# A change to a kernel

A Trainium2 kernel in raw Bass. Each change is traced through the code before it is run; then its result is given, and at the end why.

## The inputs

From the reference program:

~~~python
kernel_name = 'mk_recurrent_d2_jaxref_r8_8e7c6c'
~~~

The reference program's inputs, by name, type and shape:

~~~text
L0_attn_x: float32 [1, 2048, 128]
L0_attn_Wq: float32 [128, 128]
L0_attn_bq: float32 [128]
L0_attn_Wk: float32 [128, 128]
L0_attn_bk: float32 [128]
L0_attn_Wv: float32 [128, 128]
L0_attn_bv: float32 [128]
L0_ffn_Wqkv: float32 [384, 128]
L0_ffn_bqkv: float32 [384]
L0_ffn_Wo: float32 [128, 128]
L0_ffn_bo: float32 [128]
L0_ffn_g1: float32 [128]
L0_ffn_be1: float32 [128]
L0_ffn_g2: float32 [128]
L0_ffn_be2: float32 [128]
L0_ffn_Wg: float32 [8, 128]
L0_ffn_W1: float32 [8, 128, 512]
L0_ffn_b1: float32 [8, 512]
L0_ffn_W2: float32 [8, 512, 128]
L0_ffn_b2: float32 [8, 128]
L1_attn_W_qkv: float32 [128, 384]
L1_attn_W_out: float32 [128, 128]
L1_ffn_g1: float32 [128]
L1_ffn_g2: float32 [128]
L1_ffn_Wq: float32 [128, 128]
L1_ffn_Wkc: float32 [32, 128]
L1_ffn_Wvc: float32 [32, 128]
L1_ffn_Wo: float32 [128, 128]
L1_ffn_Wr: float32 [8, 128]
L1_ffn_expert_bias: float32 [8]
L1_ffn_sW1: float32 [128, 128]
L1_ffn_sW2: float32 [128, 128]
L1_ffn_sW3: float32 [128, 128]
L1_ffn_eW1: float32 [8, 128, 128]
L1_ffn_eW2: float32 [8, 128, 128]
L1_ffn_eW3: float32 [8, 128, 128]
~~~

## The kernel

This version passes the check below. Parts that the changes do not touch are left out, as marked.

~~~python
import math
from contextlib import ExitStack
import concourse.bass as bass
from concourse import mybir
P = 128
T = 2048
NT = T // P
D = 128
F32 = mybir.dt.float32
F32R = mybir.dt.float32r
BF16 = mybir.dt.bfloat16
I32 = mybir.dt.int32
# ... lines 13 to 15 left out
AX = mybir.AxisListType
# ... lines 17 to 23 left out
CS = 64
NC = T // CS
H1 = 16
D1 = D // H1
VZ = 6 * D1
GC = NC // 4
HG = 4
# ... lines 31 to 73 left out
EARLY = 9
TG = 4
NG = NT // TG
class Region:
# ... lines 78 to 81 left out
    def take(self, *shape):
# ... lines 83 to 91 left out
        return a.rearrange(f"p ({' '.join(names)}) -> p {' '.join(names)}", **dict(zip(names, shape)))
class Link:
    def __init__(self, engine, sem):
        self.engine, self.sem, self.n = engine, sem, 0
# ... lines 96 to 109 left out
def over_tiles(tile):
    for i in range(NT):
        tile(i, i % 2, first=i == 0, more=i + 1 < NT)
# ... lines 113 to 125 left out
def cuts(sizes):
    at, found = 0, []
    for n in sizes:
        found.append((at, at + n))
        at += n
    return found
def bass_recurrent_two_layers(nc, A, out):
    with ExitStack() as ctx:
        def sb(name, shape, dt=F32):
            return ctx.enter_context(nc.sbuf_tensor(name, shape, dt))
        def sem(name):
            return ctx.enter_context(nc.semaphore(name))
        ps = ctx.enter_context(nc.psum_tensor("ps", [P, 8, 512], F32))
        slots_in = nc.dram_tensor("slots_in", [WINDOWS * P, D], F32, kind="Internal").ap()
        slots_out = nc.dram_tensor("slots_out", [WINDOWS * P, D], F32, kind="Internal").ap()
        chunk_sums = nc.dram_tensor("chunk_sums", [NC, 2 * D], F32, kind="Internal").ap()
# ... lines 142 to 162 left out
        before = sb("before", [P, P])
        causal = sb("causal", [P, P])
        zeros = sb("zeros", [P, D])
        amask = sb("amask", [P, CS])
        mask4 = sb("mask4", [P, HG])
        ident_b = sb("ident_b", [P, P], BF16)
        amask_b = sb("amask_b", [P, CS], BF16)
# ... lines 170 to 220 left out
        each_group = [slice(TG * g, TG * (g + 1)) for g in range(NG)]
        region.reset()
        sm = region.take(2, H1, CS)
        p1T = region.take(H1 // 2, P)
        q1T = region.take(T)
# ... lines 226 to 228 left out
        k4 = region.take(2, GC, HG, CS)
# ... lines 230 to 232 left out
        mx1 = region.take(2, H1)
# ... lines 234 to 276 left out
        halves = [slice(NT - TG, NT - TG // 2), slice(NT - TG // 2, NT)]
# ... lines 278 to 280 left out
        s_x = [sem(f"s_x{g}") for g in range(NG)]
        s_w0 = sem("s_w0"); s_rows0 = sem("s_rows0"); s_wexp = sem("s_wexp")
        s_const = sem("s_const"); s_zero = sem("s_zero"); s_zeroed = sem("s_zeroed")
        dve_step = sem("dve_step"); pool_step = sem("pool_step"); act_step = sem("act_step")
        var_ready = [sem(f"var{n}_ready") for n in range(5)]
        rstd_ready = [sem(f"rstd{n}_ready") for n in range(5)]
        xn_ready = sem("xn_ready"); bq_ready = sem("bq_ready")
        d_filled = sem("d_filled"); d_drained = sem("d_drained")
        a_filled = sem("a_filled"); a_drained = sem("a_drained")
        logits_filled = sem("logits_filled"); y0_ready = sem("y0_ready"); yn_ready = sem("yn_ready")
        y_ready = sem("y_ready"); onehot_ready = sem("onehot_ready")
        slot_ready = sem("slot_ready"); scattered = sem("scattered"); wexp_ready = sem("wexp_ready")
        score_done = sem("score_done"); nmax_ready = sem("nmax_ready"); prob_ready = sem("prob_ready")
        xg_loaded = sem("xg_loaded"); xg_turned = sem("xg_turned"); xgT_ready = sem("xgT_ready")
        h_done = sem("h_done"); even_ready = sem("even_ready"); odd_ready = sem("odd_ready"); w1s_ready = sem("w1s_ready")
        o_done = sem("o_done"); og_ready = sem("og_ready"); og_stored = sem("og_stored")
        gathered = [sem(f"gathered{g}") for g in range(NG)]
        s_out = sem("s_out"); fin_ready = sem("fin_ready")
        s_w1 = sem("s_w1")
# ... lines 300 to 306 stand in the diff
        s1_filled = sem("s1_filled"); s1_ready = sem("s1_ready"); omT_filled = sem("omT_filled"); omT_ready = sem("omT_ready")
        mo_filled = sem("mo_filled"); x2_ready = sem("x2_ready"); nxT_filled = sem("nxT_filled"); nxT_ready = sem("nxT_ready")
        lg_filled = sem("lg_filled"); lg_ready = sem("lg_ready"); rpow_ready = sem("rpow_ready"); euler_ready = sem("euler_ready")
        nx_ready = sem("nx_ready"); wmq_ready = sem("wmq_ready"); rstdq_ready = sem("rstdq_ready"); q_high_ready = sem("q_high_ready"); q_low_ready = sem("q_low_ready")
        mx_filled = sem("mx_filled"); mx_read = sem("mx_read"); m_turned = sem("m_turned")
        tile_ready = sem("tile_ready"); q_turned = sem("q_turned"); qm_ready = sem("qm_ready")
        sum_step = sem("sum_step"); sum_ready = sem("sum_ready"); last_sum_ready = sem("last_sum_ready"); oT_ready = sem("oT_ready"); o_turned = sem("o_turned")
        mr_ready = sem("mr_ready"); st_filled = sem("st_filled"); p_whole = sem("p_whole"); round_done = sem("round_done")
        om_read = sem("om_read"); om_ready = sem("om_ready"); m_step = sem("m_step")
        eh_ready = sem("eh_ready"); el_ready = sem("el_ready"); xh_ready = sem("xh_ready"); xl_ready = sem("xl_ready")
        rx_ready = sem("rx_ready"); rexp_ready = sem("rexp_ready");
        h1_filled = sem("h1_filled"); h13_filled = sem("h13_filled"); sg_ready = sem("sg_ready"); h1T_ready = sem("h1T_ready"); e_filled = sem("e_filled")
        e_read = sem("e_read"); last_ready = sem("last_ready"); g1_ready = sem("g1_ready"); prod_ready = sem("prod_ready")
        def window_experts(engine, i):
            _, e = nc.values_load_multi_w_load_instructions(
                wexp[0:1, bass.ds(i * GROUP, GROUP)], engines=(engine,), min_val=0, max_val=E0 - 1,
                skip_runtime_bounds_check_because="wexp is a count of experts, and taken to at most E0 - 1")
            return e
        small = NT // 2
        scores_of = lambda i: ps[:, 4 + (2 * (i % 2) if i < small else 0):8, :].rearrange("p b c -> p (b c)")[:, 0:(i + 1) * P]
# ... lines 327 to 330 left out
        prob_of = lambda i: prob_flat[:, i % 4 * (T // 2):][:, 0:(i + 1) * P] if i < small else prob[:, i % 2, 0:(i + 1) * P]
        def bank(n):
            return ps[:, n, :]
        small = NT // 2
        early_order = [("mha", g) for g in range(NG)]
        early_order += [("yn", 0), ("k", 0), ("k", 1), ("turn_y", 0), ("norm", 0), ("yn", 1), ("k", 2), ("k", 3), ("turn_y", 1), ("norm", 1),
                        ("logits", 0), ("yn", 2), ("q", 0), ("q", 1), ("turn_y", 2), ("norm", 2), ("logits", 1), ("yn", 3), ("q", 2),
                        ("turn_y", 3), ("logits", 2), ("logits", 3), ("q", 3)]
        early_order += [("v", 0), ("v", 1), ("v", 2), ("router", 0), ("norm", 3), ("ranks", 0), ("v", 3), ("scores", 0), ("scores", 1)]
        for i in range(EARLY):
            if i + 2 < EARLY:
                early_order.append(("scores", i + 2))
            early_order.append(("values", i))
            if i == 0:
                early_order.append(("slots", 0))
            if i == 2:
                early_order.append(("windows", 0))
        after = {EARLY + 1: [("added", 0), ("added", 1)],
                 EARLY + 2: [("added", 2), ("added", 3)],
# ... lines 350 to 356 stand in the diff
            if i == EARLY + 4:
                late_order += [("gate", 0), ("gated", 0)]
            if i + 2 < NT:
                late_order.append(("scores", i + 2))
            late_order += after.get(i, [])
        attention_fill = {stage: NG + n for n, stage in enumerate(
            b for b in early_order + late_order if b[0] in ("values", "mha", "turn_y", "ranks"))}
        D_FILLS = dict(zip(
            ("xnT", "attention"),
            (a for a, _ in cuts([4, len(attention_fill)]))))
        A_FILLS = dict(zip(("proj", "turn"), (a for a, _ in cuts([16, sum(i // 4 + 1 for i in range(NT))]))))
        beside = {0: [("turn1", 1)], 1: [("k1", 1), ("q1", 1), ("expand", 1), ("gated", 3)],
                  2: [("v1", 1), ("turn1", 2)],
                  3: [("turn1", 3), ("qkv", 0), ("qkv", 1)], 4: [("k1", 2), ("q1", 2), ("expand", 2), ("split", 0), ("xsum", 0)],
                  5: [("qkv", 2), ("qkv", 3)], 6: [("v1", 2), ("kaT", 0), ("split", 1)], 7: [("qkv", 4), ("qkv", 5)],
                  8: [("k1", 3), ("q1", 3), ("expand", 3), ("cum", 0), ("split", 2)],
                  9: [("kaT", 1), ("qkv", 6), ("product", 0), ("product", 1)],
                  10: [("v1", 3), ("qkv", 7)],                  11: [("kaT", 2), ("cross", 0), ("product", 2), ("split", 3), ("query_tile", 0), ("query_tile", 1)],
                  12: [("cross", 1), ("query", 0), ("product", 3), ("weighted", 0)],
                  13: [("kaT", 3), ("cross", 2), ("weighted", 1), ("added1", 0)],
                  14: [("cross", 3), ("query", 1), ("weighted", 2), ("added1", 1)], 15: [("weighted", 3), ("added1", 2)]}
        chunk_order = []
# ... lines 379 to 399 stand in the diff
                chunk_order.append(("chunk_turn", i - 1))
            chunk_order += more[2:]
            if i >= NT - 1:
                chunk_order += [("max0", u) for u in FIRST_MAXIMA[i - NT + 1]]
        chunk_order.append(("chunk_out", NT - 1))
        drains = dict(turn1=1, k1=1, q1=1, v1=2, qkv=1, kaT=1, cum=1, cross=1, query=1)
        fills = [("turn1", 0), ("q1", 0), ("v1", 0)] + [b for b in chunk_order if b[0] in drains]
        fill_of = {b: n for n, b in enumerate(fills)}
        drained_before, drained_by = {}, {}
        for n, b in enumerate(fills):
            drained_before[b] = drained_by[fills[n - 1]] if n else 0
# ... lines 411 to 417 stand in the diff
        def _(sp):
            for g, r in enumerate(each_group):
                sp.dma_start(x[:, r, :], A["x"].rearrange("(t p) d -> p t d", p=P)[:, r, :]).then_inc(s_x[g], 16)
            sp.dma_start(w0[:, :], A["w0"]).then_inc(s_w0, 16)
            sp.dma_start(cols0[:, :], A["cols0"]).then_inc(s_w0, 16)
            sp.dma_start(wgT[:, :], A["wgT"]).then_inc(s_w0, 16)
            sp.dma_start(rows0[:, :], A["rows0"].partition_broadcast(P)).then_inc(s_rows0, 16)
            sp.wait_ge(s_zero, 1)
            sp.dma_start(slots_in.rearrange("(w p) d -> p w d", p=P),
                         zeros[:, :].unsqueeze(1).broadcast_to([P, WINDOWS, D])).then_inc(s_zeroed, 16)
            sp.dma_start(w1[:, :, :], A["w1"]).then_inc(s_wexp, 16)
            sp.dma_start(b1_col[:, :, :], A["b1"]).then_inc(s_wexp, 16)
            sp.dma_start(w2[:, :, :, :], A["w2"]).then_inc(s_wexp, 16)
            sp.dma_start(b2_row[:, :, :], A["b2"].partition_broadcast(P)).then_inc(s_wexp, 16)
            sp.dma_start(wl1[:, :], A["wl1"]).then_inc(s_w1, 16)
            sp.dma_start(eb_row[:, :], A["rows1"].partition_broadcast(P)).then_inc(s_w1, 16)
            sp.dma_start(g1_cols[:, :], A["g1c"]).then_inc(s_w1, 16)
            sp.dma_start(e13[:, :, :], A["e13"]).then_inc(s_w1, 16)
# ... lines 436 to 459 left out
        def _(pool):
# ... lines 461 to 524 left out
            for h in range(2):
                link.mark(pool.memset(pair_ones[CS * h:CS * (h + 1), h * D1:(h + 1) * D1], 1.0))
                link.mark(pool.memset(pair_ones[CS * h:CS * (h + 1), 4 * D1 + h * D1:4 * D1 + (h + 1) * D1], 1.0))
            link.wait()
            link.mark(pool.tensor_copy(ident_b[:, :], ident[:, :]))
            blocks = head_blocks[:, :].rearrange("p (h d) -> p h d", d=D1)
            link(pool.affine_select(out=blocks, in_=blocks, compare_op=ALU.is_ge, fill=0.0,
                                    base=0, pattern=[[-D1, H1], [0, D1]], channel_multiplier=1))
            link(pool.affine_select(out=blocks, in_=blocks, compare_op=ALU.is_ge, fill=0.0,
                                    base=D1 - 1, pattern=[[D1, H1], [0, D1]], channel_multiplier=-1))
            for c in range(2):
                v_ = amask[CS * c:CS * (c + 1), :]
                link(pool.affine_select(out=v_, in_=v_, compare_op=ALU.is_ge, fill=MASKED / SC1,
                                             base=0, pattern=[[-1, CS]], channel_multiplier=1))
            for g in range(D // 32):
                m_ = mask4[32 * g:32 * (g + 1), :]
                link(pool.affine_select(out=m_, in_=m_, compare_op=ALU.is_ge, fill=0.0,
                                        base=0, pattern=[[-D1, HG]], channel_multiplier=1))
                link(pool.affine_select(out=m_, in_=m_, compare_op=ALU.is_ge, fill=0.0,
                                             base=D1 - 1, pattern=[[D1, HG]], channel_multiplier=-1))
            link.mark(pool.tensor_copy(amask_b[:, :], amask[:, :]))
# ... lines 546 to 559 left out
            def rows_weighted(g):
                r = each_group[g]
                pool.wait_ge(z_ready, g + 1)
                pool.wait_ge(d_drained, attention_fill["values", TG * g + TG - 1] + 1)
# ... lines 564 to 576 left out
            def expand_keys(g):
                pool.wait_ge(f_drained, drained_by["k1", g])
                if g >= 2:
                    pool.wait_ge(s_done, TG * (g - 1))
                for h in range(HG):
                    ins = pool.tensor_scalar(k4[:, g % 2, :, h, :], kraw[:, :].rearrange("p (c s) -> p c s", s=CS), mask4[:, h:h + 1],
# ... lines 583 to 590 left out
            def cross_product(g):
                pool.wait_ge(f_drained, max(drained_by["cum", 0], drained_by["q1", g]))
                if g >= 2:
                    pool.wait_ge(f_filled, fill_of["cross", g - 2] + 1)
                pool.tensor_tensor(qk[:, g % 2, :].rearrange("p (c s) -> p c s", s=CS),
                                   q1T[:, tokens(g)].rearrange("p (c s) -> p c s", s=CS),
                                   cums[:, 0, GC * g:GC * (g + 1)].unsqueeze(2).broadcast_to([P, GC, CS]), ALU.mult).then_inc(qk_ready, 1)
# ... lines 598 to 604 left out
            def cross_weighted(g):
                pool.wait_ge(f_drained, drained_by["cross", g])
                c_ = crossT[:, tokens(g)].rearrange("p (c s) -> p c s", s=CS)
                v_ = cums[:, 1, GC * g:GC * (g + 1)].unsqueeze(2).broadcast_to([P, GC, CS])
# ... lines 609 to 611 left out
            def second_roots(groups):
                r = slice(TG * groups[0], TG * (groups[-1] + 1))
# ... lines 614 to 625 left out
            steps = dict(gated=rows_normalised, expand=expand_keys, split=split_keys, product=cross_product, weighted=cross_weighted, added1=cross_added)
            for stage, i in chunk_order:
                if stage in steps:
                    steps[stage](i)
# ... lines 630 to 652 left out
            def shared_divided(i):
                pool.wait_ge(om_read, OSTEPS * i + 2)
                dst = at(om, i).rearrange("p (h d) -> p h d", h=HM)
                pool.tensor_tensor(dst, ol[:, :, :], rsm[:, :].unsqueeze(2).broadcast_to([P, HM, DM]), ALU.mult).then_inc(om_ready, 1)
# ... lines 657 to 660 left out
            def shared_tile(i, parity, first=False, more=True):
# ... lines 662 to 665 left out
                for p in range(POOL_PIECES):
                    whole_sum(i, p, first)
                    if p == LOW_PIECE and more:
# ... lines 669 to 702 left out
        def _(dve):
# ... lines 704 to 742 left out
            def router(_):
# ... lines 744 to 746 left out
                link(dve.tensor_reduce(best[:, :], lg[:, :, :], AX.X, ALU.max))
                link(dve.tensor_tensor(lg[:, :, :], lg[:, :, :], best[:, :].unsqueeze(2).broadcast_to([P, NT, E0]), ALU.is_equal))
                link(dve.tensor_tensor(lg[:, :, :], lg[:, :, :], down_e[:, :, :], ALU.mult))
                link(dve.tensor_reduce(best[:, :], lg[:, :, :], AX.X, ALU.max))
                dve.tensor_tensor(onehot[:, :, :].rearrange("p e t -> p t e"), down_e[:, :, :],
                                  best[:, :].unsqueeze(2).broadcast_to([P, NT, E0]), ALU.is_equal).then_inc(onehot_ready, 1)
# ... lines 753 to 762 left out
            def slots(_):
# ... lines 764 to 769 left out
                link(dve.tensor_tensor(rank[:, :, :], rank[:, :, :], base[:, :].unsqueeze(2).broadcast_to([P, E0, NT]), ALU.add))
                link(dve.tensor_tensor(rank[:, :, :], rank[:, :, :], onehot[:, :, :], ALU.mult))
                link(dve.tensor_reduce(slot_f[:, :], rank[:, :, :].rearrange("p e t -> p t e"), AX.X, ALU.add))
                dve.tensor_copy(slot[:, :], slot_f[:, :]).then_inc(slot_ready, 1)
            def windows(_):
                link(dve.tensor_tensor(wcmp[:, :, :], end[:, :].unsqueeze(1).broadcast_to([P, WINDOWS, E0]), wstart[:, :, :], ALU.is_le))
                link(dve.tensor_reduce(wexp_f[:, :], wcmp[:, :, :], AX.X, ALU.add))
                dve.tensor_scalar(wexp[:, :], wexp_f[:, :], float(E0 - 1), None, ALU.min).then_inc(wexp_ready, 1)
            def row_max(i):
                s = scores_of(i)
                for c in range(banks_of(i)):
# ... lines 781 to 785 left out
                    if i >= 4:
                        link.mark(dve.tensor_reduce(rmax[:, i % 2, c:c + 1], some, AX.X, ALU.max))
# ... lines 788 to 790 left out
                dve.tensor_reduce(nmax[:, i:i + 1], some, AX.X, ALU.max, negate=True).then_inc(nmax_ready, 1)
            def attention_out(i):
                k = attention_fill["values", i]
# ... lines 794 to 804 left out
            steps = dict(scores=row_max, values=attention_out, mha=residual, norm=norm, turn_y=turned_y, router=router, ranks=places, slots=slots, windows=windows)
            for stage, i in early_order:
                if stage in steps:
                    steps[stage](i)
# ... lines 809 to 815 left out
            def mix(i, first=False, more=True):
# ... lines 817 to 823 left out
                if more:
# ... lines 825 to 832 left out
            mix(0, first=True)
            with dve.Fori(1, GROUPS - 1) as i:
                mix(i)
            mix(GROUPS - 1, more=False)
            def experts_added(g):
                r = each_group[g]
                dve.wait_ge(gathered[g], 16 * TG)
                link(dve.tensor_tensor(moe[:, r, :], y[:, r, :], moe[:, r, :], ALU.add))
                variances(2, g, moe)
            def gate_inputs(g):
                r = each_group[g]
                dve.wait_ge(zn_ready, TG * (g + 1))
                link(dve.tensor_tensor(moe[:, r, :], moe[:, r, :], rows(g2_row, TG), ALU.mult))
                dve.tensor_tensor(moe[:, r, :], moe[:, r, :], rows(be2_row, TG), ALU.add).then_inc(z_ready, 1)
            def gated(g):
                r = each_group[g]
                dve.wait_ge(g_ready, g + 1)
                dve.wait_ge(zs_ready, g + 1)
                link(dve.scalar_tensor_tensor(out=moe[:, r, :], in0=gt[:, r, :], scalar=1.0, in1=s0[:, r, :],
# ... lines 852 to 857 stand in the diff
                dve.wait_ge(f_filled, fill_of[stage, g] + 1)
                return dve.tensor_copy(dst, src)
            def turned1(g):
                drain1("turn1", g, xnT[:, tokens(g)], bank(fill_bank("turn1", g))).then_inc(f_drained, 1)
            def queries1(g):
                drain1("q1", g, q1T[:, tokens(g)], bank(fill_bank("q1", g))).then_inc(f_drained, 1)
            def values1(g):
                if g >= 2:
                    dve.wait_ge(pv_done, TG * (g - 1))
                else:
# ... lines 868 to 874 stand in the diff
            def high_keys(g):
                r = each_group[g]
                dve.wait_ge(f_drained, drained_by["qkv", 2 * g + 1])
                dve.tensor_copy(ka[:, r, 0:DM].bitcast(F32R), qkv[:, r, D:D + DM]).then_inc(high_ready, 1)
            def keys_turned(g):
                drain1("kaT", g, kr[0:M_ROWS, tokens(g)], bank(1)[0:M_ROWS, :]).then_inc(f_drained, 1)
            def chunk_sums(_):
                dve.wait_ge(f_drained, drained_by["turn1", 3])
                link(dve.tensor_reduce(xsum[:, :], xnT[:, :].rearrange("p (c s) -> p c s", s=CS), AX.X, ALU.add))
                link(dve.tensor_scalar(xsum[:, :], xsum[:, :], 1.0 / CS, None, ALU.mult))
                link(dve.tensor_tensor_scan(xcum[:, :], ones[:, 0:NC], xsum[:, :], 0.0, ALU.mult, ALU.add))
                dve.tensor_tensor(xcum[:, :], xcum[:, :], xsum[:, :], ALU.subtract).then_inc(xsum_ready, 1)
            def cumulated(_):
                dve.wait_ge(f_filled, fill_of["cum", 0] + 1)
                link.mark(dve.tensor_copy(cums[:, 0, :], bank(1)[:, 0:NC]))
# ... lines 890 to 905 stand in the diff
                    return
                parts = bank(0).rearrange("p (k c) -> p k c", k=2)
                dve.wait_ge(pv_done, i + 1)
                dve.reciprocal(rden[:, :], parts[:, 1, :]).then_inc(rden_ready, 1)
                dve.wait_ge(rden_ready, (i + 1) // 2)
                dve.tensor_tensor(o1T[:, (i - 1) * P:(i + 1) * P], parts[:, 0, :], rden[:, :], ALU.mult).then_inc(n_ready, 1)
            def maximum(i, u):
                dve.wait_ge(mx_filled, i * MU + u + 1)
                b = FIRST_BANKS[u % 5] if i == 0 else MAX_BANKS[(i * MU + u) % 3]
                dve.tensor_reduce(mxp[:, u // HM, u % HM:u % HM + 1], bank(b), AX.X, ALU.max).then_inc(mx_read, 1)
            def high_maximum(i, parity):
                dve.wait_ge(mx_read, i * MU + MU)
                dve.wait_ge(tile_ready, i + 1)
                if i > 0:
                    dve.wait_ge(m_step, i * MSTEPS)
                dve.tensor_reduce(negm[:, :], mxp[:, :, :], AX.X, ALU.max, negate=True).then_inc(m_step, 1)
                dve.wait_ge(m_step, i * MSTEPS + 1)
                dve.tensor_copy(qtile2[:, parity, :, R_ROWS].bitcast(F32R), negm[:, :]).then_inc(m_step, 1)
# ... lines 924 to 928 left out
            def shared_out(i):
# ... lines 930 to 935 left out
                dve.tensor_reduce(ol[:, :, :], parts, AX.X, ALU.add).then_inc(om_read, 1)
            def shared_divided(i):
                dve.wait_ge(om_read, OSTEPS * i + 2)
                dst = at(om, i).rearrange("p (h d) -> p h d", h=HM)
                dve.tensor_tensor(dst, ol[:, :, :], rsm[:, :].unsqueeze(2).broadcast_to([P, HM, DM]), ALU.mult).then_inc(om_ready, 1)
# ... lines 941 to 945 left out
            steps = dict(gated=gated, turn1=turned1, q1=queries1, v1=values1, split=high_keys, kaT=keys_turned, xsum=chunk_sums, cum=cumulated,
                         chunk_max=chunk_max, chunk_difference=chunk_difference, chunk_out=chunk_out,
                         query_tile=lambda i: query_tile(i, i % 2), max0=lambda u: maximum(0, u))
            for stage, i in chunk_order[:-1]:
                if stage in steps:
                    steps[stage](i)
# ... lines 952 to 967 left out
            def logits1(g):
                dve.wait_ge(lg_filled, g + 1)
                dve.tensor_tensor(lg1[:, each_group[g], :], bank(7)[:, 0:TG * E1].rearrange("p (t e) -> p t e", t=TG),
                                  eb_row[:, :].unsqueeze(1).broadcast_to([P, TG, E1]), ALU.add).then_inc(lg_ready, 1)
            def wide(a, r):
                return a[:, r].unsqueeze(2).broadcast_to([P, r.stop - r.start, E1])
            def router_differences(r):
                dve.wait_ge(lg_ready, r.stop // TG)
                link(dve.tensor_reduce(mrow[:, r], lg1[:, r, :], AX.X, ALU.max))
                dve.tensor_tensor(lg1[:, r, :], lg1[:, r, :], wide(mrow, r), ALU.subtract).then_inc(rx_ready, 1)
            def shares(r, exponents, n):
                dve.wait_ge(exponents, n)
                link(dve.tensor_reduce(mrow[:, r], rw[:, r, :], AX.X, ALU.add))
                link(dve.reciprocal(mrow[:, r], mrow[:, r]))
                link(dve.tensor_tensor(rw[:, r, :], rw[:, r, :], wide(mrow, r), ALU.mult))
            def largest(oh, best, r):
                link(dve.tensor_reduce(best[:, r], rw[:, r, :], AX.X, ALU.max))
                link(dve.tensor_tensor(oh[:, r, :], rw[:, r, :], wide(best, r), ALU.is_equal))
            def first_place(oh, r):
                link(dve.tensor_tensor(oh[:, r, :], oh[:, r, :], down_e[:, r, :], ALU.mult))
                link(dve.tensor_reduce(mrow[:, r], oh[:, r, :], AX.X, ALU.max))
# ... lines 989 to 1003 left out
            early_rows = slice(0, NT - 2 * TG)
            def shared_tile(i, parity, first=False, more=True):
# ... lines 1006 to 1124 left out
        def _(act):
# ... lines 1126 to 1176 left out
            def score(i):
                waiting.extend(pieces_of(i))
                if i < 2 or i == EARLY:
# ... lines 1180 to 1190 left out
            steps = dict(scores=score, values=value, yn=lambda g: normalise(1, g, y, y, yn_ready), k=lambda g: projected(1, g),
                         q=lambda g: projected(2, g), v=lambda g: projected(3, g))
            for stage, i in early_order:
                if stage in steps:
                    steps[stage](i)
# ... lines 1196 to 1217 left out
            def first_keys(heads):
# ... lines 1219 to 1221 left out
                for h in heads:
                    ins = act.activation(k4[:, 0, :, h, :], bank(fill_bank("k1", 0)).rearrange("p (c s) -> p c s", s=CS), ACT.Copy,
                                         scale=mask4[:, h:h + 1])
                if h == HG - 1:
# ... lines 1226 to 1231 left out
            def values1(g):
                act.wait_ge(f_filled, fill_of["v1", g] + 1)
# ... lines 1234 to 1237 left out
                act.activation(vz[0:CS, g % 2, :, :].rearrange("p n (x h d) -> p n x h d", x=3, h=2)[:, :, 0:3:2, 0, :],
                               bank(fill_bank("v1", g))[0:CS, :].rearrange("p (n e d) -> p n e d", e=2, d=D1), ACT.Copy).then_inc(f_drained, 1)
            def gate(g):
# ... lines 1241 to 1251 left out
            steps = dict(scores=score, values=late_value, gate=gate, v1=values1,
                         scaled=lambda g: normalise(2, g, moe, moe, zn_ready),
                         xn1=lambda g: normalise(3, g, x, xn, xn_ready))
            for stage, i in late_order:
                if stage in steps:
                    steps[stage](i)
# ... lines 1258 to 1270 left out
            def chunk_exponents(i):
                act.wait_ge(s_read, i + 1)
                act.activation(sm[:, i % 2, :, :], sm[:, i % 2, :, :], ACT.Exp, scale=SC1).then_inc(p_ready, 1)
            def chunk_turned(i):
# ... lines 1275 to 1277 left out
                act.activation(p1T[:, :, :], ps[:, 2:4, :].rearrange("p b (n c) -> p (b n) c", c=P), ACT.Copy).then_inc(pT_ready, 1)
# ... lines 1279 to 1313 left out
            steps = dict(k1=keys1, v1=values1, qkv=projected1, cross=cross, query=first_queries,
                         xn1=lambda g: normalise(3, g, x, xn, xn_ready),
                         query_tile=lambda i: query_tile(i, i, first=True),
                         exponents=chunk_exponents, chunk_turn=chunk_turned)
            for stage, i in chunk_order:
                if stage in steps:
                    steps[stage](i)
# ... lines 1321 to 1341 left out
            drained = dict(s1=rows1_projected, omT=outputs_turned, nxT=rows_turned1)
            def shared_tile(i, parity, first=False, more=True):
                if still(i, 2):
                    query_tile(i + 2, parity)
                for k in range(PAIRS):
# ... lines 1347 to 1352 left out
                    if k == TURN_SLOT // 2 and more:
# ... lines 1354 to 1399 left out
        def _(pe):
# ... lines 1401 to 1409 left out
            W = dict(q=w0[:, 0:D], k=w0[:, D:2 * D], v=w0[:, 2 * D:3 * D], vf=w0[:, 3 * D:4 * D], o=w0[:, 4 * D:5 * D])
# ... lines 1411 to 1458 left out
            def scores(i):
# ... lines 1460 to 1489 left out
            def values(i):
                o = d_fill(attention_fill["values", i])
                last = None
                for b in range(0, i + 1, 4):
                    k = turn_probs(i, b)
                    if i + 2 < EARLY and b == min(4, i // 4 * 4):
                        scores(i + 2)
# ... lines 1497 to 1506 left out
            def turn_next(g):
                o = fill("turn1", g)
# ... lines 1509 to 1520 left out
            def keys1(g):
                if g == 0:
                    pe.wait_ge(s_w1, 80)
                    pe.wait_ge(f_drained, drained_by["turn1", 0])
# ... lines 1525 to 1527 left out
            def queries1(g):
                pe.matmul(fill("q1", g), wq1, xnT[:, tokens(g)], start=True, stop=True).then_inc(f_filled, 1)
            def values1(g):
                o = fill("v1", g)
                heads = wv1.rearrange("p (m h d) -> p m h d", h=2, d=D1)
                for c in range(GC):
                    for h in range(2):
                        ins = pe.matmul(o[CS * h:CS * (h + 1), CS * c:CS * (c + 1)], xnT[:, CS * (GC * g + c):CS * (GC * g + c + 1)],
                                        heads[:, :, h, :], start=True, stop=True)
                ins.then_inc(f_filled, 1)
            steps = dict(scores=lambda i: scores(i) if i < 2 else None, values=values, mha=mha, turn_y=turn_y, logits=logits, ranks=ranks, v=project_values,
                         k=lambda g: project(1, W["k"], g), q=lambda g: project(2, W["q"], g))
            for stage, i in early_order:
                if stage in steps:
                    steps[stage](i)
            pe.wait_ge(wexp_ready, 1)
            pe.wait_ge(s_wexp, 64)
            pe.wait_ge(d_drained, attention_fill["values", EARLY - 1] + 1)
            pe.wait_ge(prob_ready, probs_before(EARLY))
# ... lines 1547 to 1569 left out
            def mix(i, first=False, more=True):
# ... lines 1571 to 1578 left out
                if more:
# ... lines 1580 to 1586 left out
            mix(GROUPS - 1, more=False)
            pe.wait_ge(og_ready, GROUPS * GROUP)
            last_tile = {4: turn_next, 8: keys1, 12: queries1}
            steps = dict(scores=scores, values=values, v1=values1)
            for stage, i in late_order:
                if stage in steps:
                    steps[stage](i)
# ... lines 1594 to 1598 left out
                W3 = D + 2 * DM
                o = fill("qkv", u)
                pe.wait_ge(wmq_ready, 1)
                for n in range(2):
                    ins = pe.matmul(o[:, W3 * n:W3 * (n + 1)], xnT[:, P * (2 * u + n):P * (2 * u + n + 1)], wmq, start=True, stop=True)
                ins.then_inc(f_filled, 1)
            def turn_keys(g):
                o = fill("kaT", g)
                pe.wait_ge(ka_ready, 2 * g + 2)
                for t in range(TG):
                    ins = pe.transpose(o[0:M_ROWS, P * t:P * (t + 1)], ka[:, TG * g + t, :], ident[:, :])
                ins.then_inc(f_filled, 1)
            def cumulate(_):
                o = fill("cum", 0)
                pe.wait_ge(xsum_ready, 1)
                pe.matmul(o[:, 0:NC], wk1, xcum[:, :], start=True, stop=True)
                pe.matmul(o[:, NC:2 * NC], wv1, xcum[:, :], start=True, stop=True).then_inc(f_filled, 1)
            def cross(g):
                o = fill("cross", g)
# ... lines 1618 to 1651 stand in the diff
                    pe.wait_ge(pT_ready, i)
                flat = sm[:, i % 2, :, :].rearrange("p h s -> p (h s)")
                for n in range(H1 // 2):
                    ins = pe.transpose(ps[:, 2 + n // 4, P * (n % 4):P * (n % 4 + 1)], flat[:, P * n:P * (n + 1)], ident[:, :])
                ins.then_inc(p_turned, 1)
            def chunk_weigh(i):
                g, o = i // TG, bank(0)
                if i == 0:
                    pe.wait_ge(d_drained, D_FILLS["attention"] + len(attention_fill))
                pe.wait_ge(pT_ready, i + 1)
                pe.wait_ge(f_drained, drained_by["v1", g])
                if i >= 2:
                    pe.wait_ge(n_ready, i // 2)
                for c in range(2):
                    for e in range(2):
                        for j in range(4):
# ... lines 1668 to 1680 stand in the diff
                    o = d_fill(k0 + g)
                    for t in range(4 * g, 4 * g + 4):
                        if ready is not None:
                            pe.wait_ge(ready, first + t + 1)
                        ins = pe.transpose(o[:, P * (t % 4):P * (t % 4 + 1)], src[:, t, :], ident[:, :])
                    ins.then_inc(d_filled, 1)
            last_use = []
            def seven(drained, count):
                while last_use:
                    pe.wait_ge(*last_use.pop())
                last_use.append((drained, count))
                return bank(7)
            def turn_queries(i, parity, first=False):
                pe.wait_ge(tile_ready, i + 1)
                pe.wait_ge(q_low_ready, i + 1)
                seven(qm_ready, i + 1)
                for h in range(HM):
                    ins = pe.transpose(bank(7)[0:R_ROWS, P * h:P * (h + 1)], qtile2[:, parity, h, 0:R_ROWS], ident[:, :])
                ins.then_inc(q_turned, 1)
# ... lines 1700 to 1725 left out
            def weigh(i, r, first):
                if r == 0 and not first:
                    pe.wait_ge(oT_ready, i)
                for t in ROUNDS[r]:
                    g = t % PARTS
                    pe.wait_ge(p_whole, i * NT + t + 1)
                    pe.matmul(bank(6)[DM * g:DM * (g + 1), :], qkv[:, t, D + DM:D + 2 * DM],
                              pm[:, t // 2 % HELD, t % 2 * HM * P:(t % 2 + 1) * HM * P],
                              start=(t < PARTS), stop=(t + PARTS >= NT), skip_group_check=True)
                if r < POOL_PIECES:
                    pe.wait_ge(sum_ready, i * POOL_PIECES + r + 1)
                else:
                    pe.wait_ge(last_sum_ready, i + 1)
                pe.matmul(bank(6)[DM * PARTS:P, :], ones[:, 0:DM], sp[:, r % SUM_RING, :], start=(r == 0), stop=(r == NR - 1),
                          skip_group_check=True).then_inc(round_done, 1)
            def turn_rows(i):
                pe.wait_ge(oT_ready, i + 1)
                seven(om_read, OSTEPS * (i + 1))
                for h in range(HM):
                    ins = pe.transpose(bank(7)[:, h * P:(h + 1) * P], oT[:, h * P:(h + 1) * P], ident[:, :])
                ins.then_inc(o_turned, 1)
            def first_queries(i):
                o = fill("query", i)
                pe.wait_ge(tile_ready, i + 1)
                pe.wait_ge(q_low_ready, i + 1)
                for h in range(HM):
                    ins = pe.transpose(o[0:R_ROWS, P * h:P * (h + 1)], qtile2[:, i, h, 0:R_ROWS], ident[:, :])
                ins.then_inc(f_filled, 1)
            def first_maximum(u):
# ... lines 1755 to 1767 stand in the diff
            turn_maxima(0, 0)
            pe.wait_ge(pT_ready, NT)
            pe.wait_ge(mx_read, MU)
            def project_rows(g):
                pe.wait_ge(o1_ready, g + 1)
                o = seven(s1_ready, g + 1)
                for t in range(TG):
                    ins = pe.matmul(o[:, P * t:P * (t + 1)], o1T[:, P * (TG * g + t):P * (TG * g + t + 1)], wout1, start=True, stop=True)
                ins.then_inc(s1_filled, 1)
            def turn_outputs(g):
                pe.wait_ge(om_ready, TG * (g + 1))
                o = seven(omT_ready, g + 1)
                for t in range(TG):
                    ins = pe.transpose(o[:, P * t:P * (t + 1)], om[:, TG * g + t, :], ident[:, :])
                ins.then_inc(omT_filled, 1)
            def project_outputs(g):
                pe.wait_ge(omT_ready, g + 1)
                o = seven(x2_ready, g + 1)
                for t in range(TG):
# ... lines 1787 to 1800 left out
            prepared = dict(s1=project_rows, omT=turn_outputs, mo=project_outputs, nxT=turn_rows1, lg=logits1)
            def shared_tile(i, parity, first=False, more=True):
                for t in range(NT):
# ... lines 1804 to 1811 left out
                    if t == TURN_SLOT and more:
# ... lines 1813 to 1825 left out
            def hidden(j, e):
# ... lines 1827 to 1832 left out
                for w in range(2):
                    c = slice(w * D, (w + 1) * D)
# ... lines 1835 to 1859 left out
def layouts(np, i):
# ... lines 1861 to 1863 left out
    return dict(
# ... lines 1865 to 1882 left out
def kernel(**inputs):
# ... lines 1884 to 1886 left out
    arrays = layouts(np, inputs)
    shape = tuple(inputs["L0_attn_x"].shape)
# ... lines 1889 to 1894 left out
~~~

## The check

Each version is built for the chip and then run in the instruction-level simulator with its race detector on. The run must end, and the outputs must be finite and agree with the reference within bounds. A version can fail by a data race, a semaphore race, a deadlock, NaN or inf, wrong values, a read of memory that it has not written, or a refusal by the build. The simulator fills memory that was never written with NaN and refuses most reads of bytes that still belong to an earlier tile.

## Change 1, to the kernel above

~~~diff
--- before.py
+++ after.py
@@ -300,7 +300,7 @@
         zn_ready = sem("zn_ready"); z_ready = sem("z_ready"); zs_ready = sem("zs_ready"); xn0_ready = sem("xn0_ready"); g_ready = sem("g_ready"); x1_ready = sem("x1_ready")
         xsum_ready = sem("xsum_ready"); mask_ready = sem("mask_ready"); zeros_ready = sem("zeros_ready")
         k0_filled = sem("k0_filled"); k4_ready = sem("k4_ready"); f_filled = sem("f_filled"); f_drained = sem("f_drained")
-        s_done = sem("s_done"); half_done = sem("half_done"); s_read = sem("s_read"); mx1_ready = sem("mx1_ready")
+        s_done = sem("s_done"); s_read = sem("s_read"); mx1_ready = sem("mx1_ready")
         p_ready = sem("p_ready"); p_turned = sem("p_turned"); pT_ready = sem("pT_ready"); pv_done = sem("pv_done")
         rden_ready = sem("rden_ready"); n_ready = sem("n_ready"); high_ready = sem("high_ready"); ka_ready = sem("ka_ready")
         qk_ready = sem("qk_ready"); cv_ready = sem("cv_ready"); o1_ready = sem("o1_ready")
@@ -350,7 +350,7 @@
                  EARLY + 3: [("scaled", 0), ("scaled", 1), ("inputs", 0), ("inputs", 1)],
                  EARLY + 4: [("gate", 1), ("scaled", 2), ("scaled", 3), ("inputs", 2), ("gated", 1)],
                  EARLY + 5: [("gate", 2), ("turn1", 0), ("inputs", 3), ("q1", 0), ("gated", 2)],
-                 EARLY + 6: [("v1", 0), ("gate", 3), ("xn1", 1), ("xn1", 2)]}
+                 EARLY + 6: [("v1", 0), ("deviation", 2), ("gate", 3), ("xn1", 1), ("xn1", 2)]}
         late_order = [("scores", EARLY), ("scores", EARLY + 1)]
         for i in range(EARLY, NT):
             late_order.append(("values", i))
@@ -379,21 +379,17 @@
         for i in range(NT + 2):
             more = beside.get(i, [])
             if i < NT:
-                chunk_order.append(("chunk_scores", i))
+                chunk_order += [("chunk_scores", i), ("chunk_max", i)]
             chunk_order += more[0:1] if i else []
-            if i < NT:
-                chunk_order.append(("chunk_rest", i))
-            if i < NT:
-                chunk_order.append(("chunk_max", i))
             if i >= 2:
                 chunk_order.append(("chunk_weigh", i - 2))
-            chunk_order += more[1:2]
             if i == 1:
                 chunk_order.append(("exponents", 0))
             if i < NT:
                 chunk_order.append(("chunk_difference", i))
             if i == 0:
                 chunk_order += more
+            chunk_order += more[1:2] if i else []
             if 2 <= i <= NT:
                 chunk_order.append(("chunk_out", i - 2))
             if 1 <= i <= NT:
@@ -411,7 +407,6 @@
             drained_by[b] = drained_before[b] + drains[b[0]]
         tokens = lambda g: slice(512 * g, 512 * (g + 1))
         fill_bank = lambda stage, g: {"turn1": 4, "k1": 5, "q1": 6, "v1": 7}[stage] if g == 0 and stage in ("turn1", "k1", "q1", "v1") else 1
-        slot_of = lambda m: 4 * (m // 2 % 2) + 2 * (m // 4) + m % 2
         rows = lambda r, n: r.unsqueeze(1).broadcast_to([P, n, D])
         block = ctx.enter_context(nc.Block())
         @block.sync
@@ -852,6 +847,9 @@
                                               op0=ALU.add, op1=ALU.mult))
                 dve.scalar_tensor_tensor(out=x[:, r, :], in0=moe[:, r, :], scalar=0.5, in1=x[:, r, :],
                                          op0=ALU.mult, op1=ALU.add).then_inc(x1_ready, 1)
+                if g != 2:
+                    deviation(g)
+            def deviation(g):
                 dve.wait_ge(x1_ready, g + 1)
                 variances(3, g, x)
             def drain1(stage, g, dst, src):
@@ -868,7 +866,7 @@
                     dve.wait_ge(zeros_ready, 1)
                 drain1("v1", g, vz[CS:P, g % 2, :, :].rearrange("p n (x h d) -> p n x h d", x=3, h=2)[:, :, 0:3:2, 1, :],
                        bank(fill_bank("v1", g))[CS:P, :].rearrange("p (n e d) -> p n e d", e=2, d=D1)).then_inc(f_drained, 1)
-            steps = dict(scores=row_max, values=attention_out, added=experts_added, inputs=gate_inputs, gated=gated, turn1=turned1, q1=queries1, v1=values1)
+            steps = dict(scores=row_max, values=attention_out, added=experts_added, inputs=gate_inputs, gated=gated, deviation=deviation, turn1=turned1, q1=queries1, v1=values1)
             for stage, i in late_order:
                 if stage in steps:
                     steps[stage](i)
@@ -890,16 +888,16 @@
                 link(dve.tensor_scalar(cums[:, 1, :], bank(1)[:, NC:2 * NC], 0.25, None, ALU.mult))
                 dve.sem_inc(f_drained, 1)
             def scores_of1(i):
-                b = 4 + 2 * (i % 2)
-                return ps[:, b:b + 2, :].rearrange("p b (h s) -> p (b h) s", s=CS)
+                return ps[:, 4:8, 0:HG * CS].rearrange("p b (h s) -> p b h s", s=CS)
             def chunk_max(i):
                 dve.wait_ge(s_done, i + 1)
-                dve.tensor_reduce(mx1[:, i % 2, :], scores_of1(i), AX.X, ALU.max).then_inc(mx1_ready, 1)
+                dve.tensor_reduce(mx1[:, i % 2, :].rearrange("p (b h) -> p b h", h=HG), scores_of1(i), AX.X, ALU.max).then_inc(mx1_ready, 1)
             def chunk_difference(i):
                 dve.wait_ge(mx1_ready, i + 1)
                 if i >= 2:
                     dve.wait_ge(p_turned, i - 1)
-                dve.tensor_tensor(sm[:, i % 2, :, :], scores_of1(i), mx1[:, i % 2, :].unsqueeze(2).broadcast_to([P, H1, CS]),
+                dve.tensor_tensor(sm[:, i % 2, :, :].rearrange("p (b h) s -> p b h s", h=HG), scores_of1(i),
+                                  mx1[:, i % 2, :].rearrange("p (b h) -> p b h", h=HG).unsqueeze(3).broadcast_to([P, H1 // HG, HG, CS]),
                                   ALU.subtract).then_inc(s_read, 1)
             def chunk_out(i):
                 if i % 2 == 0:
@@ -1618,34 +1616,27 @@
                 pe.wait_ge(qk_ready, g + 1)
                 pe.matmul(o, head_blocks[:, :], qk[:, g % 2, :], start=True, stop=True).then_inc(f_filled, 1)
             def chunk_scores(i):
-                g, p = i // TG, i % 2
+                g = i // TG
                 pe.wait_ge(f_drained, drained_by["q1", g])
                 pe.wait_ge(k4_ready, g + 1)
-                if i == 1:
+                if i == 0:
                     pe.wait_ge(f_drained, drained_by["v1", 0])
-                if i >= 2:
-                    pe.wait_ge(s_read, i - 1)
-                for c in range(2):
-                    for b in range(2):
-                        k = CS * ((c + b) % 2)
-                        o = ps[CS * c:CS * (c + 1), 4 + 2 * p + b, :].rearrange("p (h s) -> p h s", s=CS)
-                        pe.matmul(o, ident_b[k:k + CS, k:k + CS], amask_b[k:k + CS, :].unsqueeze(1).broadcast_to([CS, H1 // 2, CS]),
+                if i >= 1:
+                    pe.wait_ge(s_read, i)
+                n = HG * CS
+                for r in range(H1 // HG):
+                    k = slice(CS * (r // 2), CS * (r // 2 + 1))
+                    for c in range(2):
+                        o = ps[CS * c:CS * (c + 1), 4 + r, 0:n].rearrange("p (h s) -> p h s", s=CS)
+                        pe.matmul(o, ident_b[k, k], amask_b[k, :].unsqueeze(1).broadcast_to([CS, HG, CS]),
                                   start=True, stop=False, skip_group_check=True)
-                head_products(i, 0).then_inc(half_done, 1)
-            def head_products(i, wave):
-                g, p, n = i // TG, i % 2, HG * CS
-                for b in range(2):
+                for r in range(H1 // HG):
+                    rows_ = slice(32 * r, 32 * (r + 1))
                     for c in range(2):
-                        k = (b + c + wave) % 2
-                        r = slice(32 * (2 * k + b), 32 * (2 * k + b + 1))
-                        ins = pe.matmul(ps[CS * c:CS * (c + 1), 4 + 2 * p + b, n * k:n * (k + 1)],
-                                        q1T[r, P * i + CS * c:P * i + CS * (c + 1)],
-                                        k4[r, g % 2, 2 * (i % TG) + c, :, :].rearrange("p h s -> p (h s)"),
+                        ins = pe.matmul(ps[CS * c:CS * (c + 1), 4 + r, 0:n], q1T[rows_, P * i + CS * c:P * i + CS * (c + 1)],
+                                        k4[rows_, g % 2, 2 * (i % TG) + c, :, :].rearrange("p h s -> p (h s)"),
                                         start=False, stop=True, skip_group_check=True)
-                return ins
-            def chunk_rest(i):
-                pe.wait_ge(half_done, i + 1)
-                head_products(i, 1).then_inc(s_done, 1)
+                ins.then_inc(s_done, 1)
             def chunk_turn(i):
                 pe.wait_ge(p_ready, i + 1)
                 if i >= 1:
@@ -1668,13 +1659,13 @@
                             at_ = P * (i % 2) + CS * c
                             pe.matmul(o[32 * j:32 * (j + 1), at_:at_ + CS],
                                       vz[:, g % 2, 4 * (2 * (i % TG) + c) + j, 2 * D1 * e:2 * D1 * (e + 2)],
-                                      p1T[:, slot_of(2 * j + e), CS * c:CS * (c + 1)], start=(e == 0), stop=(e == 1),
+                                      p1T[:, 2 * j + e, CS * c:CS * (c + 1)], start=(e == 0), stop=(e == 1),
                                       skip_group_check=True)
                 for e in range(2):
                     for j in range(4):
                         at_ = P * (2 + i % 2)
                         ins = pe.matmul(o[32 * j:32 * (j + 1), at_:at_ + P], pair_ones[:, 2 * D1 * e:2 * D1 * (e + 2)],
-                                        p1T[:, slot_of(2 * j + e), :], start=(e == 0), stop=(e == 1), skip_group_check=True)
+                                        p1T[:, 2 * j + e, :], start=(e == 0), stop=(e == 1), skip_group_check=True)
                 ins.then_inc(pv_done, 1)
             def turn1(k0, src, ready, first):
                 for g in range(4):
@@ -1755,13 +1746,13 @@
                 if u == 0:
                     pe.wait_ge(f_drained, drained_by[fills[-1]])
                 elif u == 1:
-                    pe.wait_ge(s_read, NT - 1)
+                    pe.wait_ge(s_read, NT)
                 elif u == 3:
                     pe.wait_ge(s_read, NT)
                 maximum(0, u, 0, first=True)
             steps = dict(turn1=turn_next, k1=keys1, q1=queries1, v1=values1, qkv=project1, kaT=turn_keys, cum=cumulate, cross=cross,
                          query=first_queries, max0=first_maximum,
-                         chunk_scores=chunk_scores, chunk_rest=chunk_rest, chunk_turn=chunk_turn, chunk_weigh=chunk_weigh)
+                         chunk_scores=chunk_scores, chunk_turn=chunk_turn, chunk_weigh=chunk_weigh)
             for stage, i in chunk_order:
                 if stage in steps:
                     steps[stage](i)
~~~

### Trace

1. Hunks in order.
   - Semaphore `half_done` goes.
   - `("deviation", 2)` enters `after[EARLY + 6]`.
   - In `chunk_order`, `chunk_rest` goes, `chunk_max` comes right after `chunk_scores`, and `more[1:2]` moves behind `chunk_difference`.
   - `slot_of` goes.
   - `gated` keeps its variance step for g != 2 only. `deviation` is a new DVE stage and joins the late `steps`.
   - `scores_of1` becomes banks 4 to 7, columns 0 to 255. `chunk_max` and `chunk_difference` use 4-D views.
   - PE `chunk_scores` is one piece over four banks. `head_products` and `chunk_rest` go.
   - `chunk_weigh` indexes `p1T` by `2 * j + e`.
   - `first_maximum(1)` waits for `s_read` NT, and the PE `steps` lose `chunk_rest`.

2. Head layout. H1 = 16, D1 = 8, HG = 4, so rows 32r to 32r+31 hold heads 4r to 4r+3. The new product puts head 4r+h in bank 4+r, columns 64h. The view "p b h s" gives b = r, and `sm` under `(b h)` gets index 4b+h, the natural order. The old layout had bank b and place k with r = 2k+b, hence `slot_of(m) = 4 * (m // 2 % 2) + 2 * (m // 4) + m % 2`. Transpose n now takes heads 2n and 2n+1, so pair m lies at `p1T[:, m]`. Both `p1T` reads in `chunk_weigh`, numerator and denominator, are changed. No `slot_of` remains in the printed lines.

3. Shapes. `ps[:, 4:8, 0:256]` becomes [128, 4, 4, 64]. The reduce over X gives [128, 4, 4], and `mx1[:, i % 2, :]` with 16 columns splits to the same. The subtract takes in1 as [128, 4, 4, 1] broadcast to [128, 4, 4, 64], and out `sm` as [128, 4, 4, 64]. Does the instruction hold these? Each operand has three free dims. In0 folds to [512, 4], [1, 256] on its own, and in1 to [1, 16], [0, 64]. The Trainium skill's page "DVE: scalar operands, raw-bit mode, write accounting and state across instructions" gives tensor_tensor three 3-D patterns, with partitions counted apart in the SBUF description. Only in0 is in PSUM, so the limit of one PSUM tensor input is kept.

4. Mask matmuls. For r = 0, 1, k is rows 0 to 63; for r = 2, 3, rows 64 to 127. `ident_b[k, k]` is a 64x64 identity. `amask_b[k, :]` is the same triangle in both halves, since the pool loop over c builds each with base 0. Output is [64, 4, 64] on partitions 64c. start=True clears bank 4+r on the two quadrants of c only, so c = 1 does not clear c = 0. The products with start=False cover exactly columns 0 to 255 whose bits the mask set. They add. Columns 256 to 511 are never read.

5. Do two row tiles meet in one bank, now that `half_done` is gone? Bank 4: mask from rows 0-63, product from rows 0-31. Bank 5: mask 0-63, product 32-63. Bank 6: mask 64-127, product 64-95. Bank 7: mask 64-127, product 96-127. Each product's rows lie inside its own mask's rows, so no disjoint row tile touches the bank. The old second wave came from the other 64 rows, which is what `half_done` separated. The two values of c are column tiles in different quadrants, which may share a bank.

6. First use of banks 4 to 7 at i = 0. The first fills sit in turn1 = 4, k1 = 5, q1 = 6, v1 = 7. Fill drains are turn1 1, q1 1, v1 2, so `drained_by["q1", 0]` = 2 and `drained_by["v1", 0]` = 4. The wait for 2 frees banks 4 and 6. `k4_ready` 1 follows the ACT keys that read bank 5. The wait for 4, moved from i == 1 to i == 0, frees bank 7 after both DVE and ACT read it. Could another increment meet the value 4? The next fill, turn1 1, is issued by PE after `chunk_scores(0)`, so no.

7. Reuse. At i = 1 PE waits for `s_read` 1, that is difference 0; at i = 8, `s_read` 8; at i = 15, `s_read` 15. Difference i-1 itself waits for `mx1_ready` i, so both DVE reads are over. `mx1[i % 2]`: chunk_max i waits for `s_done` i+1, which PE reaches only after difference i-1, so difference i-2 has ended. `sm[i % 2]` keeps the `p_turned` i-1 wait. One increment of `s_done` on the last matmul, r = 3, c = 1, covers all sixteen, since the skill's TensorE page says matmuls complete in program order. `expand_keys` waits on the same count for `k4`.

8. Deadlock through the new order. A wait is safe if its producer stands earlier in the list. Scores i needs difference i-1, an iteration earlier. Difference i needs `chunk_turn(i - 2)`, from iteration i-1. Turn i-1 needs exponents of i-1, after difference i-1. Weigh i-2 needs turn i-2. For i = 4, 8, 12 the keys come from expand 1 at iteration 1, expand 2 at 4, expand 3 at 8. v1 2 at iteration 6 needs `pv_done` 4 from weigh 3 at iteration 5; v1 3 at 10 needs 8 from weigh 7 at 9.

9. `more[1:2]` moved. The entries are q1 1, turn1 2, qkv 0, q1 2, qkv 3, kaT 0, qkv 5, q1 3, qkv 6, qkv 7, cross 0, query 0, cross 2, query 1 and added1 2. They pass only difference i and, at i = 1, exponents 0; neither waits on them. Relative order among fills is more[0], more[1], more[2:] as before, so `drained_by` is unchanged. At i = 0 `more` has one entry and `if i else []` stops a repeat.

10. Deviation. `late_order` runs gated 2 at i = 14, then values 15, v1 0, deviation 2. `deviation` waits for `x1_ready` 3 itself, and g = 2 is called once. Gated 3, at iteration 1, runs deviation 3 afterwards, so the variances keep order 0, 1, 2, 3. ACT's xn1 2 stands after deviation 2 in the list. Can DVE's v1 0 now wait on Pool while Pool waits on variance 2? It waits `zeros_ready`; the Pool lines that increment it are left out, so this stays open with no printed cycle.

11. End. `first_maximum(1)` writes where chunk 15 may still be read, since every chunk now holds all four banks. The wait rises to `s_read` 16. u = 0 waits for the last fill's drain; `FIRST_BANKS` is left out, but the old s_read-free wait likely means a bank outside 4 to 7.

12. Weighing: layout, bits, bank sharing and reuse all close. The riskiest new access is the mask write of chunk 0 into bank 7, closed by `pe.wait_ge(f_drained, drained_by["v1", 0])` under `if i == 0`. The remaining doubt is the unseen Pool order around `zeros_ready`. The version is expected to pass.

Verdict before the run: it passes the check (chance of passing: 87 in 100).

### Result

The version passed the check.

## Why change 1 passed

A near version failed with a data race:

~~~text
PsumBankConflict: PSUM bank conflict (core 0): PE WRITE(ps) and the earlier DVE READ(ps) both use PSUM bank 4, partitions 0-31, and nothing orders them: the earlier instruction is DVE instruction #458 and engine PE is only synchronized with DVE instructions through #457.
Prior Instruction I-2166 : DVE TensorReduce wait:S[s_done]>=16 out=[dt.float32@region_set+15504:[[23872, 128], [1, 16]]] in=[dt.float32@ps_set+2048:[[4096, 128], [512, 4], [64, 4], [1, 64]]] op=AluOpType.max axis=AxisListType.X  update:S[mx1_ready]++1
[cut]
~~~

From that version to this one:

~~~diff
--- before.py
+++ after.py
@@ -351,5 +351,5 @@
                  EARLY + 4: [("gate", 1), ("scaled", 2), ("scaled", 3), ("inputs", 2), ("gated", 1)],
                  EARLY + 5: [("gate", 2), ("turn1", 0), ("inputs", 3), ("q1", 0), ("gated", 2)],
-                 EARLY + 6: [("v1", 0), ("gate", 3), ("xn1", 1), ("xn1", 2)]}
+                 EARLY + 6: [("v1", 0), ("deviation", 2), ("gate", 3), ("xn1", 1), ("xn1", 2)]}
         late_order = [("scores", EARLY), ("scores", EARLY + 1)]
         for i in range(EARLY, NT):
@@ -848,4 +848,7 @@
                 dve.scalar_tensor_tensor(out=x[:, r, :], in0=moe[:, r, :], scalar=0.5, in1=x[:, r, :],
                                          op0=ALU.mult, op1=ALU.add).then_inc(x1_ready, 1)
+                if g != 2:
+                    deviation(g)
+            def deviation(g):
                 dve.wait_ge(x1_ready, g + 1)
                 variances(3, g, x)
@@ -864,5 +867,5 @@
                 drain1("v1", g, vz[CS:P, g % 2, :, :].rearrange("p n (x h d) -> p n x h d", x=3, h=2)[:, :, 0:3:2, 1, :],
                        bank(fill_bank("v1", g))[CS:P, :].rearrange("p (n e d) -> p n e d", e=2, d=D1)).then_inc(f_drained, 1)
-            steps = dict(scores=row_max, values=attention_out, added=experts_added, inputs=gate_inputs, gated=gated, turn1=turned1, q1=queries1, v1=values1)
+            steps = dict(scores=row_max, values=attention_out, added=experts_added, inputs=gate_inputs, gated=gated, deviation=deviation, turn1=turned1, q1=queries1, v1=values1)
             for stage, i in late_order:
                 if stage in steps:
@@ -1744,5 +1747,5 @@
                     pe.wait_ge(f_drained, drained_by[fills[-1]])
                 elif u == 1:
-                    pe.wait_ge(s_read, NT - 1)
+                    pe.wait_ge(s_read, NT)
                 elif u == 3:
                     pe.wait_ge(s_read, NT)
~~~

The easiest place to break is the hand-over of banks 4 to 7 to the first maxima. Before the change chunk 15, an odd chunk, used banks 6 and 7, so `pe.wait_ge(s_read, NT - 1)` (difference 14 done) was enough protection for bank 4. The change makes `scores_of1` read `ps[:, 4:8, 0:HG * CS]` for every chunk, so chunk 15 also reads bank 4. At `u == 1` the version waits for `pe.wait_ge(s_read, NT)`. Difference 15 gives that increment, and it waits for `mx1_ready` 16, so both DVE reads are over.

The near version keeps `NT - 1`. Its message names the DVE TensorReduce with `wait:S[s_done]>=16`, reading four banks at stride 512: `chunk_max(15)`. PE was synchronized with DVE only through #457, one short of #458. The PE write is likely `first_maximum(1)`; the message does not print that instruction and `FIRST_BANKS` is left out.

The deciding rule is that PE and another engine may not access one bank and quadrant unordered. It comes from the message and from the Trainium skill's PSUM page, where such overlap raises `PSUM_COLLISION`. A chip run of either version: not run.

The trace in hindsight. Step 11 decided it: it found that every chunk now holds all four banks and that the wait rises to `s_read` 16. Step 12 ranks the bank 7 write of chunk 0 as riskiest, though the near version broke at the wait of step 11.

Step 9 is false in "`if i else []` stops a repeat": with one entry at i = 0, `more[1:2]` is already empty, so there is no repeat to stop.

The bank of u = 0 in step 11 is a guess from the left-out `FIRST_BANKS`. The pass settles step 10's doubt about `zeros_ready` for the simulator.

To carry over. When a change makes every iteration use PSUM banks that alternate iterations used before, recheck the waits of the next user of those banks: a count one short of the last read was enough only under the alternation.
